# A change to a kernel

A Trainium2 kernel in raw Bass. Each change is traced through the code before it is run; then its result is given, and at the end why.

## The inputs

From the reference program:

~~~python
kernel_name = 'mk_prb_d1_jaxref_r8_7be27f'
_drawn_inputs = setup_inputs
def setup_inputs(seed: int=0):
    np.random.seed(seed)
    _w = jnp.asarray
    def _L0_attn_setup():
        import jax, jax.numpy as jnp
        import numpy as np
        N, L, D_IN, H, HD, D_OUT = (4, 256, 128, 16, 64, 128)
        DIM = H * HD
        key = jax.random.key(seed)
        ks = jax.random.split(key, 5)
        s_in = 1.0 / np.sqrt(D_IN)
        s_d = 1.0 / np.sqrt(DIM)
        return {'data': jax.random.normal(ks[0], (N, L, D_IN), jnp.float32), 'W_qkv': jax.random.uniform(ks[1], (D_IN, 3 * DIM), jnp.float32, -s_in, s_in), 'b_qkv': jax.random.uniform(ks[2], (3 * DIM,), jnp.float32, -s_in, s_in), 'W_out': jax.random.uniform(ks[3], (DIM, D_OUT), jnp.float32, -s_d, s_d), 'b_out': jax.random.uniform(ks[4], (D_OUT,), jnp.float32, -s_d, s_d)}
    _L0_attn_in = _L0_attn_setup()
    def _L0_ffn_setup():
        import jax, jax.numpy as jnp
        import numpy as np
        from jax import lax
        T, B, I, M, O = (32, 64, 128, 128, 128)
        def _xavier(key, shape):
            fan_out, fan_in = shape
            limit = float(np.sqrt(6.0 / (fan_in + fan_out)))
            return jax.random.uniform(key, shape, jnp.float32, -limit, limit)
        key = jax.random.key(seed)
        ks = jax.random.split(key, 9)
        x = jax.random.normal(ks[0], (T, B, I), jnp.float32)
        return {'x': x, 'wf': _xavier(ks[1], (M, I)), 'uf': _xavier(ks[2], (M, M)), 'bf': jnp.zeros((M,), jnp.float32), 'wi': _xavier(ks[3], (M, I)), 'ui': _xavier(ks[4], (M, M)), 'bi': jnp.zeros((M,), jnp.float32), 'wc': _xavier(ks[5], (M, I)), 'uc': _xavier(ks[6], (M, M)), 'bc': jnp.zeros((M,), jnp.float32), 'wo': _xavier(ks[7], (O, I)), 'uo': _xavier(ks[8], (O, M)), 'bo': jnp.zeros((O,), jnp.float32), 'in_c': jnp.zeros((M,), jnp.float32)}
    _L0_ffn_in = _L0_ffn_setup()
    _d = {'L0_attn_data': _L0_attn_in['data'], 'L0_attn_W_qkv': _L0_attn_in['W_qkv'], 'L0_attn_b_qkv': _L0_attn_in['b_qkv'], 'L0_attn_W_out': _L0_attn_in['W_out'], 'L0_attn_b_out': _L0_attn_in['b_out'], 'L0_ffn_wf': _L0_ffn_in['wf'], 'L0_ffn_uf': _L0_ffn_in['uf'], 'L0_ffn_bf': _L0_ffn_in['bf'], 'L0_ffn_wi': _L0_ffn_in['wi'], 'L0_ffn_ui': _L0_ffn_in['ui'], 'L0_ffn_bi': _L0_ffn_in['bi'], 'L0_ffn_wc': _L0_ffn_in['wc'], 'L0_ffn_uc': _L0_ffn_in['uc'], 'L0_ffn_bc': _L0_ffn_in['bc'], 'L0_ffn_wo': _L0_ffn_in['wo'], 'L0_ffn_uo': _L0_ffn_in['uo'], 'L0_ffn_bo': _L0_ffn_in['bo'], 'L0_ffn_in_c': _L0_ffn_in['in_c']}
    _x0 = _d['L0_attn_data']
    _d['L0_attn_data'] = jax.random.normal(jax.random.fold_in(jax.random.key(seed), 1), (8, 512, 128), dtype=_x0.dtype)
    del _x0
    return _d
def setup_inputs(seed=0):
    import zlib
    import numpy as np
    out = dict(_drawn_inputs(seed))
    spreads = {'L0_ffn_bf': (0.0, 0.736),
     'L0_ffn_bi': (0.0, 0.698),
     'L0_ffn_bc': (0.0, 0.1),
     'L0_ffn_bo': (0.0, 0.1),
     'L0_ffn_in_c': (0.0, 0.8)}
    factors = {'L0_attn_W_qkv': 3.775, 'L0_attn_b_out': 3.666}
    for name, (base, spread) in spreads.items():
        noise = np.random.default_rng([zlib.crc32(name.encode()), seed]).standard_normal(out[name].shape)
        drawn = base * np.exp(spread * noise) if base else spread * noise
        out[name] = jnp.asarray(drawn.astype(out[name].dtype))
    for name, factor in factors.items():
        out[name] = (out[name] * factor).astype(out[name].dtype)
    return out
~~~

## The kernel

This version passes the check below. Parts that the changes do not touch are left out, as marked.

~~~python
import concourse.bass as bass
from concourse import mybir
from contextlib import ExitStack
def build_block(nc, data, W_qkv, b_qkv, W_out, b_out, wf, uf, bf, wi, ui, bi, wc, uc, bc, wo, uo, bo, in_c, out):
    f32 = mybir.dt.float32
    f32r = mybir.dt.float32r
    ALU = mybir.AluOpType
    ACT = mybir.ActivationFunctionType
    AX = mybir.AxisListType
    P = 128
    N, L, D = data.shape
    DIM = W_qkv.shape[1] // 3
    PAIRS = DIM // P
    HD = P // 2
    TB = L // P
    SCALE = float(HD) ** -0.5
# ... lines 17 to 21 left out
    OWN = [slice(0, HD), slice(HD, P)]
    AUX = [slice(0, 1), slice(HD, HD + 1)]
    data_t = data.rearrange("n (b p) d -> p n b d", p=P)
# ... lines 25 to 29 left out
    with ctx:
        def sb(name, shape, dt=f32):
            return ctx.enter_context(nc.sbuf_tensor(name, shape, dt))
        def sem(name):
            return ctx.enter_context(nc.semaphore(name))
        ident = sb("ident", [P, P])
        ones = sb("ones", [P, HD])
        bcol = sb("bcol", [P, 32])
        bhalf = sb("bhalf", [P, 2])
        bfin = sb("bfin", [P, 1])
        probs = sb("probs", [P, 2, 2, TB, L])
        XH = sb("XH", [P, 2, L], f32r)
        XL = sb("XL", [P, 2, L], f32r)
        WH = sb("WH", [P, 3 * DIM], f32r)
        WL = sb("WL", [P, 3 * DIM], f32r)
# ... lines 45 to 47 left out
        VALL = sb("VALL", [P, TB, DIM])
# ... lines 49 to 54 left out
        MROW = sb("MROW", [P, 2, 2, L], f32r)
# ... lines 56 to 67 left out
        RES = sb("RES", [P, TB, D])
        XN = sb("XN", [P, 3, TB, D])
# ... lines 70 to 76 left out
        TT = sb("TT", [P, 2, 32])
        epst = sb("epst", [P, 1])
        spare = sb("spare", [P, 2])
        stats = sb("stats", [P, N, TB, 6])
        std = sb("std", [P, N, TB])
        mv = sb("mv", [P, N, TB, 2])
        rstd = sb("rstd", [P, N, TB])
# ... lines 84 to 86 left out
        def x_raw(n):
            if n < 3:
                return XN[:, n, :, :]
            return (blocks_of(OT[:, :]), blocks_of(TG[:, :]), RES[:, :, :], blocks_of(U[:, 2, :]),
                    blocks_of(U[:, 3, :]))[n - 3]
        x_store = nc.dram_tensor("x_store", [N, 2, P, L], f32, kind="Internal").ap()
        W_raw = probs[:, 0, :, :, :].rearrange("p a b l -> p (a b l)")[:, 0:3 * DIM]
# ... lines 94 to 99 left out
        st = ctx.enter_context(nc.psum_tensor("st", [P, 2, 2, L], f32))
        mx = ctx.enter_context(nc.psum_tensor("mx", [P, 2, L], f32))
        pv = ctx.enter_context(nc.psum_tensor("pv", [P, L], f32))
        misc = ctx.enter_context(nc.psum_tensor("misc", [P, L], f32))
        first_v = [pv[:, :], misc[:, :], pv[:, :], misc[:, :]]
        first_q = [st[:, 0, 0, :], st[:, 1, 0, :], pv[:, :], st[:, 0, 0, :]]
        first_k = [st[:, 0, 1, :], st[:, 1, 1, :], misc[:, :], st[:, 0, 1, :]]
        folded = st[:, 0, 0, 0:1]
        q_banks, k_banks = [st[:, 0, 0, :], st[:, 1, 0, :]], [st[:, 0, 1, :], st[:, 1, 1, :]]
        value_banks = [pv[:, :], misc[:, :]]
        GATES = (1, 0, 2)
        gate_banks = [misc[:, :], mx[:, 0, :], mx[:, 1, :]]
        def x_bank(n):
            return pv[:, :] if n else mx[:, 0, :]
        w_banks = [pv[:, :], misc[:, :]]
# ... lines 115 to 121 stand in the diff
                                                             sem("bias_fold"), sem("bias_fin"))
        gw_tr, gw_raw, gw_hi, gw_lo = sem("gw_tr"), sem("gw_raw"), sem("gw_hi"), sem("gw_lo")
# ... lines 124 to 130 stand in the diff
            sem("h_done"), sem("ht_done"))
        q_done, k_done, v_done, den_done, o_done, tr_done = (
            sem("q_done"), sem("k_done"), sem("v_done"), sem("den_done"), sem("o_done"), sem("tr_done"))
        st_done, mx_done, pv_done = sem("st_done"), sem("mx_done"), sem("pv_done")
        v_evac, q_hi, k_hi, exp_done, pv_evac, o_evac = (
            sem("v_evac"), sem("q_hi"), sem("k_hi"), sem("exp_done"),
            sem("pv_evac"), sem("o_evac"))
        q_lo, k_lo, red_done, tt_done, den_used, r16_done, rd_done, out_done = (
            sem("q_lo"), sem("k_lo"), sem("red_done"), sem("tt_done"), sem("den_used"), sem("r16_done"),
            sem("rd_done"), sem("out_done"))
        sum_part, sum_done, norm_done, last_norm = sem("sum_part"), sem("sum_done"), sem("norm_done"), sem("last_norm")
        d_m, d_r = [sem("d_m_even"), sem("d_m_odd")], sem("d_r")
        out_turned = sem("out_turned")
        wo_hi, wo_lo, ah_done, al_done = sem("wo_hi"), sem("wo_lo"), sem("ah_done"), sem("al_done")
        ld_again = [sem("ld_again6"), sem("ld_again7")]
        d_store, d_last, d_first = [sem("d_store_even"), sem("d_store_odd")], sem("d_last"), sem("d_first")
        early_in, early_turned, early_done, early_out = sem("early_in"), sem("early_turned"), sem("early_done"), sem("early_out")
        four_done, four_turned, four_inverted = sem("four_done"), sem("four_turned"), sem("four_inverted")
        d_xs, d_res, out_rows = sem("d_xs"), sem("d_res"), sem("out_rows")
        def wait(eng, s, value):
            if not (isinstance(value, int) and value <= 0):
                eng.wait_ge(s, value)
        def fours(n, j):
            return STRETCHES * n + j + 1
        def joined(s):
            return U[:, s % 4, :]
        def placed(n, s):
            return (STRETCHES * n + s // 2 + 1) * 64
        def cell_step(n, j):
            return STRETCHES * n + j if isinstance(n, int) and n < 2 else N
        def batches(eng, step):
            step(0, True, False)
            step(1, False, False)
# ... lines 164 to 183 stand in the diff
                sp.dma_start(x_store[n, 1, :, :], XL[:, n % 2, :].bitcast(f32)).then_inc(d_store[n % 2], 16)
            def load_x(n, hi, lo, landed):
                for i in range(2):
                    if not isinstance(n, int) or n % 2 == i:
                        sp.wait_ge(d_store[i], 32 * (n // 2 + 1) if isinstance(n, int) else 32 * (N // 2))
                sp.dma_start(hi.bitcast(f32), x_store[n, 0, :, :]).then_inc(landed, 16)
                sp.dma_start(lo.bitcast(f32), x_store[n, 1, :, :]).then_inc(landed, 16)
            def spread_divisors(n, j):
                sp.wait_ge(four_inverted, fours(n, j) - 1)
                sp.sem_inc(passed_sp, 1)
                for a in range(2):
                    for to, of, count in ((0, 0, 32), (32, 0, 64), (96, 32, 32)):
                        sp.dma_start(RX[to:to + count, a, :],
                                     R4[HD * a + of:HD * a + of + count, :]).then_inc(d_r, 16)
            def place_max(t, s):
# ... lines 199 to 215 stand in the diff
                        for i in range(2):
                            sp.wait_ge(xn_done, TB * (4 + i))
                            sp.dma_start(x_later[i], data_t[:, 6 + i, :, :]).then_inc(ld_again[i], 16)
                    if 0 < cell_step(n, j) < N:
                        store_x(cell_step(n, j))
                    if not (first and j == 0):
                        spread_divisors(n, j)
                    if j == 0 and cell_step(n, j) == N:
                        sp.wait_ge(state_done, N + 1)
                        if last:
                            load_x(0, XH[:, 1, :], XL[:, 1, :], d_first)
                        load_x(n - 1, XH[:, 0, :], XL[:, 0, :], d_last)
                    if cell_step(n, j) == 4:
                        sp.wait_ge(xn_done, TB * 6)
# ... lines 230 to 232 left out
                    if not (last and j == 3):
                        place_max(8 * n + 2 * j + 2, 2 * j + 2)
# ... lines 235 to 241 left out
                    if j == 1 and not last:
# ... lines 243 to 246 left out
                        load_x(n + 1, XSH[:, :], XSL[:, :], d_xs)
                    if not (last and j == 3):
                        place_max(8 * n + 2 * j + 3, 2 * j + 3)
# ... lines 250 to 258 left out
            sp.dma_start(RES[:, :, :], data_t[:, N - 1, :, :]).then_inc(d_res, 16)
# ... lines 260 to 262 left out
            sp.wait_ge(early_out, 64)
        @block.gpsimd
        def _(pool):
            nc.gpsimd.memset(ident[:, :], 0.0).then_inc(id0, 1)
            pool.wait_ge(id0, 1)
            nc.gpsimd.affine_select(out=ident[:, :], in_=ident[:, :], compare_op=ALU.not_equal, fill=1.0, base=0,
                                    pattern=[[-1, P]], channel_multiplier=1).then_inc(id1, 1)
            nc.gpsimd.memset(ones[:, :], 1.0).then_inc(ones_set, 1)
            pool.wait_ge(ones_set, 1)
            nc.gpsimd.memset(MROW[:, :, :].bitcast(f32), 0.0).then_inc(pads_set, 1)
            nc.gpsimd.memset(ONEROW[:, :].bitcast(f32), 0.0).then_inc(pads_set, 1)
            pool.wait_ge(pads_set, 2)
            nc.gpsimd.memset(NM[:, :, :], 0.0).then_inc(pads_nm, 1)
            for h in range(2):
# ... lines 277 to 285 stand in the diff
                if n >= 6:
                    pool.wait_ge(ld_again[n - 6], 16)
                source = x_raw(n) if n < 6 else x_later[n - 6]
                for b in range(TB):
                    nc.gpsimd.tensor_scalar(XN[:, n % 3, b, :], source[:, b, :], mv[:, n, b, 0:1], rstd[:, n, b:b + 1],
                                            ALU.subtract, ALU.mult).then_inc(xn_done, 1)
            def lo_gates(k):
                pool.wait_ge(gw_raw, k + 1)
                pool.wait_ge(gw_hi, k + 1)
                nc.gpsimd.tensor_tensor(gwL[:, 4 * k:4 * k + 4, :], gw_half[k], gwH[:, 4 * k:4 * k + 4, :],
# ... lines 296 to 301 stand in the diff
            def normalise(t, s):
                pool.wait_ge(rd_done, t + 1)
                pool.wait_ge(pv_evac, t + 1)
                nc.gpsimd.tensor_tensor(joined(s), joined(s), RD[:, s % 2, :], ALU.mult).then_inc(norm_done, 1)
            def lo_out(t, s):
                pool.wait_ge(ah_done, t + 1)
                nc.gpsimd.tensor_tensor(AL[:, s % PAIRS, :], joined(s), AH[:, s % PAIRS, :],
                                        ALU.subtract).then_inc(al_done, 1)
            def first_sum(n, j, t, s):
                pool.wait_ge(exp_done, 4 * t + 2)
                wait(pool, four_done, fours(n, j) - 1)
                e = probs[:, s % 2, :, :, :]
                nc.gpsimd.tensor_tensor(PSUMK[:, s % 2, :, :], e[:, :, 0, :], e[:, :, 1, :], ALU.add).then_inc(sum_part, 1)
            def second_sum(t, s):
# ... lines 316 to 324 left out
            def step(n, first, last):
                for j in range(STRETCHES):
# ... lines 327 to 341 left out
                    if first and j == 0:
                        pool.wait_ge(wo_hi, 1)
                        nc.gpsimd.tensor_tensor(WOL[:, :, :], WO[:, :, :], WOH[:, :, :], ALU.subtract).then_inc(wo_lo, 1)
            batches(pool, step)
        @block.scalar
        def _(act):
            act.dma_start(brow[0:3 * PAIRS, :], b_qkv.rearrange("(c r) -> c r", r=P)).then_inc(ld_b, 16)
            for i, v in enumerate((b_out, bf, bi, bc, bo, in_c)):
                act.dma_start(brow[B_OUT + i:B_OUT + i + 1, :], v.rearrange("(a r) -> a r", a=1)).then_inc(ld_b, 16)
            act.wait_ge(eps_set, 1)
            nc.scalar.activation(spare[:, 0:1], epst[:, :], ACT.Sqrt)
            def deviation(n0, n1):
                act.wait_ge(bn_done, TB * n1)
                nc.scalar.activation(std[:, n0:n1, :], mv[:, n0:n1, :, 1], ACT.Sqrt, bias=epst[:, :]).then_inc(std_done, 1)
            def hi_x(n):
                act.wait_ge(xt_done, n + 1)
                if n >= 2:
                    act.wait_ge(d_store[n % 2], 32 * (n // 2))
# ... lines 360 to 367 stand in the diff
                if g == 2:
                    act.wait_ge(state_done, r + 1)
                nc.scalar.activation(tg[:, :] if g == 2 else gate_banks[k], gate_banks[k], ACT.Tanh,
                                     bias=bcol[:, B_C:B_C + 1] if g == 2 else bhalf[:, g:g + 1],
                                     scale=1.0 if g == 2 else 0.5).then_inc(t_done, 1)
            def hi_state(r):
                act.wait_ge(state_done, r + 1)
                nc.scalar.copy(DH[:, :], state[:, :]).then_inc(state_hi, 1)
            def tanh_h(count, out=OT):
                act.wait_ge(h_done, count)
                nc.scalar.activation(out[:, :], misc[:, :], ACT.Tanh, bias=bcol[:, B_O:B_O + 1]).then_inc(ht_done, 1)
            def hi_q(t, s, source):
                act.wait_ge(q_done, t + 1)
                wait(act, st_done, 4 * t - 12)
                nc.scalar.activation(QH[:, s % 4, :], source, ACT.Identity,
                                     bias=bcol[:, s % PAIRS:s % PAIRS + 1]).then_inc(q_hi, 1)
            def hi_k(t, s, source):
                act.wait_ge(k_done, t + 1)
                wait(act, st_done, 4 * t - 12)
                nc.scalar.activation(KH[:, s % 4, :], source, ACT.Identity,
                                     bias=bcol[:, PAIRS + s % PAIRS:PAIRS + s % PAIRS + 1]).then_inc(k_hi, 1)
            def evac_v(projected, half, tb, source):
                act.wait_ge(v_done, projected)
                nc.scalar.copy(VALL[:, tb, half * L:(half + 1) * L], source).then_inc(v_evac, 1)
            def evac_pv(t, s):
                act.wait_ge(pv_done, t + 1)
                wait(act, al_done, t - 3)
                if isinstance(t, int) and t == 2:
                    act.wait_ge(bn_done, TB * N)
                nc.scalar.copy(joined(s), value_banks[s % 2]).then_inc(pv_evac, 1)
            def hi_out(n, t, s):
# ... lines 399 to 401 left out
                nc.scalar.copy(AH[:, s % PAIRS, :], joined(s)).then_inc(ah_done, 1)
# ... lines 403 to 405 left out
                    wait(act, pv_done, t - 1)
                    wait(act, sum_done, t - 1)
                nc.scalar.activation(probs[:, s % 2, :, u, :], st[:, u % 2, :, :], ACT.Exp,
                                     scale=SCALE).then_inc(exp_done, 1)
            def hi_gates(k):
                act.wait_ge(gw_tr, k + 1)
                nc.scalar.mul(gw_half[k], w_banks[k].rearrange("p (w m) -> p w m", m=P),
                              0.5 if k else 1.0).then_inc(gw_raw, 1)
                nc.scalar.mul(gwH[:, 4 * k:4 * k + 4, :], w_banks[k].rearrange("p (w m) -> p w m", m=P),
                              0.5 if k else 1.0).then_inc(gw_hi, 1)
            deviation(0, 1)
            hi_weights(0)
            hi_x(0)
# ... lines 419 to 437 stand in the diff
                    evac_v(6 + t, 1 if j < 2 else 0, 2 * (j % 2) + k, value_banks[k])
            def step(n, first, last):
                for j in range(STRETCHES):
                    s, t, r = 2 * j, 8 * n + 2 * j, cell_step(n, j)
                    ahead = not (last and j >= 2)
                    if not (first and j == 0):
                        evac_pv(t - 1, s - 1)
                    if not (first and j < 2):
                        hi_out(n, t - 3, s - 3)
                    if first and j == 0:
                        hi_q(2, 2, first_q[2])
                    exps(t, s, 0)
                    if first and j == 0:
                        hi_k(2, 2, first_k[2])
                    for u in range(1, TB):
                        exps(t, s, u)
                    if first and j == 0:
                        hi_q(3, 3, first_q[3])
                        hi_k(3, 3, first_k[3])
                        evac_values(t, j)
                        act.wait_ge(gw_lo, 2)
                    for u in range(TB):
                        exps(t + 1, s + 1, u)
                    if ahead:
                        if not (first and j == 0):
                            evac_values(t, j)
                        for k in range(2):
                            hi_q(t + 4 + k, s + 4 + k, q_banks[k])
                            hi_k(t + 4 + k, s + 4 + k, k_banks[k])
# ... lines 467 to 476 left out
                    if last and j == 2:
                        act.wait_ge(out_turned, N - 1)
                        tanh_h(N)
                    evac_pv(t, s)
                    if first and j == 0:
                        act.wait_ge(ld_wo, 16)
                        nc.scalar.copy(WOH[:, :, :], WO[:, :, :]).then_inc(wo_hi, 1)
                    elif not (last and j == 3):
                        hi_out(n, t - 2, s - 2)
                    if first and j == 1:
                        deviation(3, N)
            batches(act, step)
        @block.vector
# ... lines 490 to 496 stand in the diff
                for b in range(TB):
                    dve.wait_ge(bn_part, TB * n + b + 1)
                    nc.vector.bn_aggr(mv[:, n, b, :], stats[:, n, b, :]).then_inc(bn_done, 1)
            def moments(n):
                spread(n)
                aggregate(n)
            def half_moments(n, half):
                spread(n, (2 * half, 2 * half + 1))
                if half:
                    aggregate(n)
            def invert(k, n0, n1):
                dve.wait_ge(std_done, k + 1)
                nc.vector.reciprocal(rstd[:, n0:n1, :], std[:, n0:n1, :]).then_inc(rstd_done, 1)
            def standardise(n):
                dve.wait_ge(rstd_done, 1)
                for b in range(TB):
# ... lines 513 to 521 stand in the diff
            def lo_state(r):
                dve.wait_ge(state_hi, r + 1)
                nc.vector.tensor_tensor(DL[:, :], state[:, :], DH[:, :], ALU.subtract).then_inc(state_lo, 1)
            def forget(r):
                dve.wait_ge(t_done, 3 * r + 2)
                dve.wait_ge(state_done, r + 1)
                nc.vector.scalar_tensor_tensor(mx[:, 0, :], mx[:, 0, :], 1.0, state[:, :], ALU.add, ALU.mult).then_inc(ab_done, 1)
            def admit(r):
                dve.wait_ge(t_done, 3 * r + 3)
                nc.vector.scalar_tensor_tensor(tg[:, :], misc[:, :], 1.0, tg[:, :], ALU.add, ALU.mult).then_inc(ab_done, 1)
            def update(r):
                dve.wait_ge(ab_done, 2 * r + 2)
                nc.vector.scalar_tensor_tensor(state[:, :], mx[:, 0, :], 0.5, tg[:, :], ALU.mult, ALU.add).then_inc(state_done, 1)
            def lo_k(t, s, source):
                dve.wait_ge(k_hi, t + 1)
                nc.vector.scalar_tensor_tensor(KL[:, s % 4, :], source,
                                               bcol[:, PAIRS + s % PAIRS:PAIRS + s % PAIRS + 1],
                                               KH[:, s % 4, :], ALU.add, ALU.subtract).then_inc(k_lo, 1)
            def lo_q(t, s, source):
                dve.wait_ge(q_hi, t + 1)
                nc.vector.scalar_tensor_tensor(QL[:, s % 4, :], source, bcol[:, s % PAIRS:s % PAIRS + 1],
                                               QH[:, s % 4, :], ALU.add, ALU.subtract).then_inc(q_lo, 1)
            def maxima(t, s, b):
                if b == 0:
                    wait(dve, tt_done, t - 1)
                dve.wait_ge(mx_done, 4 * t + b + 1)
                nc.vector.tensor_reduce(NM[:, s % 2, 0:2 * TB].rearrange("p (h b) -> p h b", h=2)[:, :, b],
                                        mx[:, :, :], AX.X, ALU.max, negate=True).then_inc(red_done, 1)
            def turn_max(n, t, s):
                dve.wait_ge(red_done, 4 * t + 4)
                wait(dve, d_m[s % 2], placed(n, s) - 64)
                nc.vector.transpose(TT[:, s % 2, :], NM[:, s % 2, :]).then_inc(tt_done, 1)
            def divisors(t, s, source, count):
                r = RD[:, s % 2, :]
                dve.wait_ge(den_done, count)
                wait(dve, norm_done, t - 1)
                nc.vector.transpose(r, source).then_inc(den_used, 1)
                dve.wait_ge(den_used, count)
                nc.vector.reciprocal(R16[:, :], r.rearrange("p (c j) -> p c j", j=32)[:, :, 0]).then_inc(r16_done, 1)
                dve.wait_ge(r16_done, count)
# ... lines 562 to 577 left out
            def join(n, last=False):
                dve.wait_ge(o_done, n + 1)
                if isinstance(n, int) and n == 0:
                    dve.wait_ge(xn_done, TB * 7)
                    nc.vector.tensor_scalar(OT[:, :], mx[:, 1, :], bfin[:, :], None, ALU.add).then_inc(o_evac, 1)
                else:
                    dve.wait_ge(ht_done, n + 1 if isinstance(n, int) else n)
                    nc.vector.scalar_tensor_tensor(OT[:, :], (mx[:, 0, :] if last else mx[:, 1, :]), bfin[:, :], OT[:, :], ALU.add,
                                                   ALU.add).then_inc(o_evac, 1)
            def turn_out(n):
                dve.wait_ge(o_evac, n + 1)
                if isinstance(n, int) and n == 0:
                    dve.wait_ge(xn_done, TB * N)
                nc.vector.transpose(turned, OT[:, :]).then_inc(out_turned, 1)
            def finish(n):
                dve.wait_ge(out_turned, n + 1)
                dve.wait_ge(d_res, 64 * n + 64)
                nc.vector.tensor_tensor(resid, turned.rearrange("p (j c) -> p j c", c=32), resid, ALU.add).then_inc(out_done, 1)
            def add_early():
                dve.wait_ge(ht_done, N - 2)
                nc.vector.transpose(turned, tg[:, :]).then_inc(early_turned, 1)
                dve.wait_ge(early_turned, 1)
                dve.wait_ge(early_in, 64)
                nc.vector.tensor_tensor(early, turned.rearrange("p (j c) -> p j c", c=32), early, ALU.add).then_inc(early_done, 1)
# ... lines 602 to 614 stand in the diff
            lo_q(0, 0, first_q[0])
            maxima(0, 0, 1)
            lo_k(0, 0, first_k[0])
            maxima(0, 0, 2)
            invert(1, 1, 3)
            lo_q(1, 1, first_q[1])
            maxima(0, 0, 3)
            turn_max(0, 0, 0)
            lo_k(1, 1, first_k[1])
            maxima(1, 1, 0)
            dve.wait_ge(bias_fold, 1)
            nc.vector.tensor_tensor(bfin[:, :], folded, bcol[:, B_OUT:B_OUT + 1], ALU.add).then_inc(bias_fin, 1)
            maxima(1, 1, 1)
            lo_state(0)
            maxima(1, 1, 2)
            lo_q(2, 2, first_q[2])
            maxima(1, 1, 3)
            turn_max(0, 1, 1)
            lo_k(2, 2, first_k[2])
            def step(n, first, last):
                for j in range(STRETCHES):
# ... lines 636 to 640 left out
                    if first and j == 0:
                        maxima(2, 2, 0)
                        lo_q(3, 3, first_q[3])
                        lo_k(3, 3, first_k[3])
                        maxima(2, 2, 1)
                        moments(3)
# ... lines 647 to 649 left out
                    elif coming:
                        for b in range(TB):
# ... lines 652 to 655 left out
                    if coming:
                        for b in range(TB):
# ... lines 658 to 686 left out
                    if last and j == 3:
                        for k in range(2):
                            normalise(t - 2 + k, s - 2 + k)
                        divisors(t, s, mx[:, 1, :], 1)
# ... lines 691 to 705 left out
        def _(pe):
# ... lines 707 to 711 left out
            def turn_x(n):
                pe.wait_ge(xn_done, TB * n + TB)
                for b in range(TB):
                    last = nc.tensor.transpose(x_bank(n)[:, b * P:(b + 1) * P], XN[:, n % 3, b, :], ident[:, :])
# ... lines 716 to 725 left out
            def project(n, s, column, done, dst):
                nn = n + s // PAIRS
                c = slice(column + (s % PAIRS) * P, column + (s % PAIRS) * P + P)
                product(dst[:, :], [(WH[:, c], XH[:, nn % 2, :]), (WL[:, c], XH[:, nn % 2, :]),
                                     (WH[:, c], XL[:, nn % 2, :])]).then_inc(done, 1)
# ... lines 731 to 742 left out
            def project_pair(s, k, t, slots):
                groups = []
                for column, dst in ((0, q_banks[k]), (DIM, k_banks[k])):
                    c = slice(column + (s % PAIRS) * P, column + (s % PAIRS) * P + P)
                    groups.append((dst, [(WH[:, c], XSH), (WL[:, c], XSH), (WH[:, c], XSL)]))
# ... lines 748 to 752 left out
            def project_values(t, j, slots, staged):
                half, tb = 1 if j < 2 else 0, 2 * (j % 2)
                c = slice(2 * DIM + half * L, 2 * DIM + (half + 1) * L)
                groups = []
                for k in range(2):
                    b = slice((tb + k) * P, (tb + k + 1) * P)
                    groups.append((value_banks[k], [(XSH[:, b], WH[:, c]), (XSL[:, b], WH[:, c]), (XSH[:, b], WL[:, c])]))
                if 0 in slots:
                    wait(pe, pv_evac, t)
                    if j == 2:
                        pe.wait_ge(d_xs, staged)
# ... lines 764 to 766 left out
            def project_v(half, tb, hi=XSH, lo=XSL, dst=misc):
                c = slice(2 * DIM + half * L, 2 * DIM + (half + 1) * L)
                b = slice(tb * P, (tb + 1) * P)
                product(dst[:, :], [(hi[:, b], WH[:, c]), (lo[:, b], WH[:, c]),
                                    (hi[:, b], WL[:, c])]).then_inc(v_done, 1)
            def score_maxima(t, s, b):
                if b == 0:
                    pe.wait_ge(q_hi, t + 1)
                    pe.wait_ge(k_hi, t + 1)
                wait(pe, red_done, 4 * t + b)
                for h in range(2):
                    last = nc.tensor.matmul(mx[:, h, :], QH[OWN[h], s % 4, b * P:(b + 1) * P], KH[OWN[h], s % 4, :],
                                            start=True, stop=True)
                last.then_inc(mx_done, 1)
            def scores(n, t, s, u, parts=range(4)):
                b = slice(u * P, (u + 1) * P)
# ... lines 783 to 785 left out
                for i in parts:
# ... lines 787 to 791 left out
                    else:
                        if u == 0:
                            pe.wait_ge(d_m[s % 2], placed(n, s))
                        for h in range(2):
                            last = nc.tensor.matmul(st[:, u % 2, h, :], ONEROW[OWN[h], :], MROW[OWN[h], s // 2 % 2, s % 2, :],
                                                    start=False, stop=True)
                        last.then_inc(st_done, 1)
            def values(n, t, s, blocks=range(TB)):
                for kb in blocks:
                    for h in range(2):
                        last = nc.tensor.matmul(value_banks[s % 2][OWN[h], :],
                                                VALL[:, kb, s * P + h * HD:s * P + (h + 1) * HD],
                                                probs[:, s % 2, h, kb, :], start=(kb == 0), stop=(kb == TB - 1))
                    if kb == TB - 1:
# ... lines 806 to 831 left out
                    last.then_inc(o_done, 1)
            def turn_out(n):
                pe.wait_ge(o_evac, n + 1)
                for b in range(TB):
                    last = nc.tensor.transpose(misc[:, b * P:(b + 1) * P], OT[:, b * P:(b + 1) * P], ident[:, :])
                last.then_inc(tr_done, 1)
            def turn_gates(k):
                pe.wait_ge(ld_w, 16 * 8)
                for i in range(4):
                    last = nc.tensor.transpose(w_banks[k][:, i * P:(i + 1) * P], w_raw[:, 4 * k + i, :], ident[:, :])
                last.then_inc(gw_tr, 1)
            def fold(pairs):
                for c in pairs:
                    last = nc.tensor.matmul(folded, WO[:, c, :], bcol[:, B_V + c:B_V + c + 1], start=(c == 0),
# ... lines 846 to 854 stand in the diff
            pe.wait_ge(wl_done[1], 1)
            project(0, 0, DIM, k_done, first_k[0])
# ... lines 857 to 882 stand in the diff
                    if k == 1:
                        pe.wait_ge(red_done, evacuated)
                    recurrence(GATES[k], XH[:, r % 2, :], XL[:, r % 2, :], gate_done, r, gate_banks[k])
            def step(n, first, last):
                for j in range(STRETCHES):
                    s, t, r = 2 * j, 8 * n + 2 * j, cell_step(n, j)
                    ahead = not (last and j >= 2)
                    coming = not (last and j == 3)
                    if first and j == 0:
                        score_maxima(1, 1, 0)
                        fold((5, 6, 7))
                        pe.wait_ge(q_lo, 2)
                        pe.wait_ge(k_lo, 2)
                        scores(0, 0, 0, 1, (0, 1, 2))
                        score_maxima(1, 1, 1)
                        pe.wait_ge(bias_fin, 1)
# ... lines 899 to 910 stand in the diff
                        scores(0, 0, 0, 3)
                        score_maxima(2, 2, 0)
                        pe.wait_ge(exp_done, 3)
                        project(0, 3, 0, q_done, first_q[3])
# ... lines 915 to 920 stand in the diff
                        pe.wait_ge(q_lo, 4)
                        pe.wait_ge(k_lo, 4)
                        scores(0, 1, 1, 0)
                        score_maxima(2, 2, 2)
                        scores(0, 1, 1, 1)
                        score_maxima(2, 2, 3)
                        scores(0, 1, 1, 2)
                        scores(0, 1, 1, 3, (0, 1))
                        score_maxima(3, 3, 0)
                        scores(0, 1, 1, 3, (2, 3))
                    elif coming:
                        if not first and j == 2:
                            pe.wait_ge(o_evac, n)
                        pe.wait_ge(state_done, r + 1)
                        score_maxima(t + 2, s + 2, 0)
# ... lines 936 to 941 left out
                    else:
# ... lines 943 to 945 left out
                        if coming:
                            score_maxima(t + 2, s + 2, 1)
# ... lines 948 to 951 left out
                        if coming:
                            score_maxima(t + 2, s + 2, 2)
# ... lines 954 to 957 left out
                        if coming:
                            score_maxima(t + 2, s + 2, 3)
# ... lines 960 to 963 left out
                        if coming:
                            score_maxima(t + 3, s + 3, 0)
# ... lines 966 to 969 left out
                        if coming:
                            score_maxima(t + 3, s + 3, 1)
                    if first and j == 0:
                        project_pair(s + 4, 0, t, (0, 1, 2))
                        score_maxima(t + 3, s + 3, 1)
                        project_pair(s + 5, 1, t, (0, 1, 2))
                        project_pair(s + 4, 0, t, (3, 4, 5))
                        score_maxima(t + 3, s + 3, 2)
                        project_pair(s + 5, 1, t, (3, 4, 5))
                        score_maxima(t + 3, s + 3, 3)
                    elif ahead:
# ... lines 981 to 983 left out
                        score_maxima(t + 3, s + 3, 2)
# ... lines 985 to 987 left out
                        score_maxima(t + 3, s + 3, 3)
# ... lines 989 to 995 left out
                    if j == 1 and not first:
# ... lines 997 to 1003 left out
                        project_out(mx[:, 1, :])
# ... lines 1005 to 1016 left out
                    if last and j == 3:
                        pe.wait_ge(pv_evac, t)
                        pe.wait_ge(al_done, 8 * N - 4)
                        project_out(mx[:, 0, :], range(PAIRS - 4))
                        pe.wait_ge(norm_done, 8 * N - 2)
                        project_whole(mx[:, 0, :], range(PAIRS - 4, PAIRS - 2))
# ... lines 1023 to 1031 left out
                    if coming and not ahead:
                        score_maxima(t + 3, s + 3, 2)
                    values(n, t, s, (2, 3))
                    if coming and not ahead:
                        score_maxima(t + 3, s + 3, 3)
                    if not coming:
                        sums(t, s, mx[:, 1, :])
# ... lines 1039 to 1056 left out
            project_whole(mx[:, 0, :], (PAIRS - 2,))
            pe.wait_ge(last_norm, 1)
            project_whole(mx[:, 0, :], (PAIRS - 1,))
# ... lines 1060 to 1079 left out
~~~

## The check

Each version is built for the chip and then run in the instruction-level simulator with its race detector on. The run must end, and the outputs must be finite and agree with the reference within bounds. A version can fail by a data race, a semaphore race, a deadlock, NaN or inf, wrong values, a read of memory that it has not written, or a refusal by the build. The simulator fills memory that was never written with NaN and refuses most reads of bytes that still belong to an earlier tile. The race detector takes semaphore waits and drains, with what follows from them, as order. Queue order serves between TensorE's matmuls and transposes, except in the row-tile case below; on another engine it does not order a compute instruction's write after an earlier compute instruction's read, whatever the distance. It also counts as data races, when nothing orders them, two engines on one PSUM bank and 32-partition quadrant, reads included; two matmuls from different row tiles of one tiling mode into one bank and quadrant; and two Pool instructions in which different Q7 cores both read or both write the same 16 partitions, the cores being counted from each operand's start partition. A wait on an engine's compute instruction covers its earlier compute instructions. Most reads of SBUF or PSUM bytes last written under another tensor's name are refused, padding included.

## Change 1, to the kernel above

~~~diff
--- before.py
+++ after.py
@@ -115,7 +115,7 @@
         passed_sp = sem("passed_sp")
         ld_x0 = sem("ld_x0")
         ld_b, ld_w, ld_wo = sem("ld_b"), sem("ld_w"), sem("ld_wo")
-        ld_x = [sem("ld_x12"), sem("ld_x34"), sem("ld_x57")]
+        ld_x = [sem("ld_x1"), sem("ld_x2"), sem("ld_x34"), sem("ld_x57")]
         ld_W = [sem("ld_Wq"), sem("ld_Wk"), sem("ld_Wv")]
         id0, id1, ones_set, pads_set, pads_nm, eps_set = sem("id0"), sem("id1"), sem("ones_set"), sem("pads_set"), sem("pads_nm"), sem("eps_set")
         bias_tr, bias_col, bias_half, bias_fold, bias_fin = (sem("bias_tr"), sem("bias_col"), sem("bias_half"),
@@ -124,7 +124,7 @@
         bn_part, bn_done, std_done, rstd_done, xn_done, xt_done, xh_done, xl_done = (
             sem("bn_part"), sem("bn_done"), sem("std_done"), sem("rstd_done"), sem("xn_done"), sem("xt_done"),
             sem("xh_done"), sem("xl_done"))
-        wh_done, wl_done = sem("wh_done"), [sem("wl_q"), sem("wl_k"), sem("wl_v")]
+        wh_done, wl_done = sem("wh_done"), [sem("wl_q"), sem("wl_k"), sem("wl_v"), sem("wl_q_rest"), sem("wl_k_rest")]
         v_half, p_half = sem("v_half"), sem("p_half")
         state_done, state_hi, state_lo, gate_done, t_done, ab_done, h_done, ht_done = (
             sem("state_done"), sem("state_hi"), sem("state_lo"), sem("gate_done"), sem("t_done"), sem("ab_done"),
@@ -164,20 +164,22 @@
             with eng.Fori(2, N - 1) as n:
                 step(n, False, False)
             step(N - 1, False, True)
+        PARTS = [slice(0, 2 * P), slice(DIM, DIM + 2 * P), slice(2 * DIM, 3 * DIM), slice(2 * P, DIM),
+                 slice(DIM + 2 * P, 2 * DIM)]
+        ROUNDED = (1, 2, 3, 4, 5)
         STANDARDISED = {(0, 0): 2, (2, 0): 3, (2, 1): 4, (3, 0): 5, (3, 1): 6, (4, 0): 7}
         block = ctx.enter_context(nc.Block())
         @block.sync
         def _(sp):
             sp.dma_start(XN[:, 0, :, :], data_t[:, 0, :, :]).then_inc(ld_x0, 16)
-            for i in range(2):
-                sp.dma_start(W_raw[:, i * DIM:(i + 1) * DIM], W_qkv[:, i * DIM:(i + 1) * DIM]).then_inc(ld_W[i], 16)
-            sp.dma_start(XN[:, 1:3, :, :], data_t[:, 1:3, :, :]).then_inc(ld_x[0], 16)
+            sp.dma_start(W_raw[:, 0:DIM], W_qkv[:, 0:DIM]).then_inc(ld_W[0], 16)
+            sp.dma_start(XN[:, 1, :, :], data_t[:, 1, :, :]).then_inc(ld_x[0], 16)
+            sp.dma_start(W_raw[:, DIM:2 * DIM], W_qkv[:, DIM:2 * DIM]).then_inc(ld_W[1], 16)
+            sp.dma_start(XN[:, 2, :, :], data_t[:, 2, :, :]).then_inc(ld_x[1], 16)
             sp.dma_start(W_raw[:, 2 * DIM:3 * DIM], W_qkv[:, 2 * DIM:3 * DIM]).then_inc(ld_W[2], 16)
             for i, w in enumerate((wf, wi, wc, wo, uf, ui, uc, uo)):
                 sp.dma_start(w_raw[:, i, :], w).then_inc(ld_w, 16)
             sp.dma_start(WO[:, :, :], Wo_v).then_inc(ld_wo, 16)
-            for n in range(3, N):
-                sp.dma_start(x_raw(n), data_t[:, n, :, :]).then_inc(ld_x[1 if n < 5 else 2], 16)
             def store_x(n):
                 sp.wait_ge(xl_done, n + 1)
                 sp.dma_start(x_store[n, 0, :, :], XH[:, n % 2, :].bitcast(f32)).then_inc(d_store[n % 2], 16)
@@ -199,17 +201,22 @@
                 sp.wait_ge(tt_done, t + 1)
                 wait(sp, st_done, 4 * t - 8 - 4 * (s % 2))
                 sp.sem_inc(passed_sp, 1)
+                for g in range(4):
+                    place_block(s, g)
+            def place_block(s, g):
                 to = MROW[0:HD + 1:HD, s // 2 % 2, s % 2, :].bitcast(f32).rearrange("p (b g i) -> p b g i", b=TB, g=4)
-                for g in range(4):
-                    of = 32 * g
-                    sp.dma_start(to[:, :, g, :], TT[of:of + 2 * TB, s % 2, :]).then_inc(d_m[s % 2], 16)
+                sp.dma_start(to[:, :, g, :], TT[32 * g:32 * g + 2 * TB, s % 2, :]).then_inc(d_m[s % 2], 16)
             sp.wait_ge(xl_done, 1)
             sp.dma_start(XSH[:, :].bitcast(f32), XH[:, 0, :].bitcast(f32)).then_inc(d_xs, 16)
             sp.dma_start(XSL[:, :].bitcast(f32), XL[:, 0, :].bitcast(f32)).then_inc(d_xs, 16)
+            sp.wait_ge(pads_set, 4)
+            sp.wait_ge(tt_done, 1)
+            for g in range(2):
+                place_block(0, g)
+            place_max(1, 1)
+            for n in range(3, N):
+                sp.dma_start(x_raw(n), data_t[:, n, :, :]).then_inc(ld_x[2 if n < 5 else 3], 16)
             store_x(0)
-            sp.wait_ge(pads_set, 4)
-            place_max(0, 0)
-            place_max(1, 1)
             def step(n, first, last):
                 for j in range(STRETCHES):
                     if cell_step(n, j) == 3:
@@ -277,9 +284,9 @@
                 nc.gpsimd.memset(ONEROW[AUX[h], :].bitcast(f32), 1.0).then_inc(pads_set, 1)
                 pool.wait_ge(pads_set, 3 + h)
             def lo_weights(i):
-                pool.wait_ge(wh_done, i + 1)
-                nc.gpsimd.tensor_tensor(WL[:, i * DIM:(i + 1) * DIM], W_raw[:, i * DIM:(i + 1) * DIM],
-                                        WH[:, i * DIM:(i + 1) * DIM], ALU.subtract).then_inc(wl_done[i], 1)
+                pool.wait_ge(wh_done, ROUNDED[i])
+                nc.gpsimd.tensor_tensor(WL[:, PARTS[i]], W_raw[:, PARTS[i]], WH[:, PARTS[i]],
+                                        ALU.subtract).then_inc(wl_done[i], 1)
             def standardise(n):
                 pool.wait_ge(rstd_done, 2 if n < 3 else 3)
                 wait(pool, xt_done, n - 2)
@@ -296,6 +303,8 @@
                                         ALU.subtract).then_inc(gw_lo, 1)
             lo_weights(0)
             lo_weights(2)
+            lo_weights(3)
+            lo_weights(4)
             standardise(1)
             for k in range(2):
                 lo_gates(k)
@@ -360,8 +369,8 @@
                     act.wait_ge(state_done, n)
                 nc.scalar.copy(XH[:, n % 2, :], x_bank(n)).then_inc(xh_done, 1)
             def hi_weights(i):
-                act.wait_ge(ld_W[i], 16)
-                nc.scalar.copy(WH[:, i * DIM:(i + 1) * DIM], W_raw[:, i * DIM:(i + 1) * DIM]).then_inc(wh_done, 1)
+                act.wait_ge(ld_W[i % 3], 16)
+                nc.scalar.copy(WH[:, PARTS[i]], W_raw[:, PARTS[i]]).then_inc(wh_done, 1)
             def tanh_gate(r, k):
                 g = GATES[k]
                 act.wait_ge(gate_done, 3 * r + k + 1)
@@ -419,19 +428,28 @@
             act.wait_ge(bias_tr, 1)
             nc.scalar.copy(bcol[:, 0:BIASES], misc[:, 0:BIASES]).then_inc(bias_col, 1)
             hi_weights(1)
+            act.wait_ge(bias_col, 1)
+            hi_q(0, 0, first_q[0])
+            hi_k(0, 0, first_k[0])
             hi_weights(2)
+            hi_q(1, 1, first_q[1])
+            hi_k(1, 1, first_k[1])
             hi_state(0)
-            for s in range(2):
-                hi_q(s, s, first_q[s])
-                hi_k(s, s, first_k[s])
             deviation(1, 3)
+            hi_weights(3)
+            hi_weights(4)
             for tb in range(TB):
                 evac_v(tb + 1, 0, tb, first_v[tb])
+            act.wait_ge(pads_set, 4)
+            act.wait_ge(tt_done, 1)
+            for g in range(2, 4):
+                to = MROW[0:HD + 1:HD, 0, 0, :].bitcast(f32).rearrange("p (b g i) -> p b g i", b=TB, g=4)
+                act.dma_start(to[:, :, g, :], TT[32 * g:32 * g + 2 * TB, 0, :]).then_inc(d_m[0], 16)
             for k in range(2):
                 hi_gates(k)
             nc.scalar.activation(spare[:, 1:2], epst[:, :], ACT.Exp)
             act.wait_ge(bias_half, 1)
-            for i in range(3):
+            for i in range(5):
                 act.wait_ge(wl_done[i], 1)
             def evac_values(t, j):
                 for k in range(2):
@@ -490,7 +508,7 @@
         def _(dve):
             nc.vector.memset(epst[:, :], EPS).then_inc(eps_set, 1)
             def spread(n, blocks=range(TB)):
-                dve.wait_ge(ld_x[(n - 1) // 2 if n < 5 else 2] if n else ld_x0, 16 if n < 3 else 32 if n < 5 else 48)
+                dve.wait_ge(ld_x[n - 1 if n < 3 else 2 if n < 5 else 3] if n else ld_x0, 16 if n < 3 else 32 if n < 5 else 48)
                 for b in blocks:
                     nc.vector.bn_stats(stats[:, n, b, :], x_raw(n)[:, b, :]).then_inc(bn_part, 1)
             def aggregate(n):
@@ -513,9 +531,9 @@
                     nc.vector.tensor_scalar(XN[:, n % 3, b, :], x_raw(n)[:, b, :], mv[:, n, b, 0:1], rstd[:, n, b:b + 1],
                                             ALU.subtract, ALU.mult).then_inc(xn_done, 1)
             def lo_weights(i):
-                dve.wait_ge(wh_done, i + 1)
-                nc.vector.tensor_tensor(WL[:, i * DIM:(i + 1) * DIM], W_raw[:, i * DIM:(i + 1) * DIM],
-                                        WH[:, i * DIM:(i + 1) * DIM], ALU.subtract).then_inc(wl_done[i], 1)
+                dve.wait_ge(wh_done, ROUNDED[i])
+                nc.vector.tensor_tensor(WL[:, PARTS[i]], W_raw[:, PARTS[i]], WH[:, PARTS[i]],
+                                        ALU.subtract).then_inc(wl_done[i], 1)
             def lo_x(n):
                 dve.wait_ge(xh_done, n + 1)
                 nc.vector.tensor_tensor(XL[:, n % 2, :], x_bank(n), XH[:, n % 2, :], ALU.subtract).then_inc(xl_done, 1)
@@ -602,13 +620,13 @@
             moments(0)
             invert(0, 0, 1)
             standardise(0)
+            moments(1)
             lo_x(0)
             lo_weights(1)
             dve.wait_ge(bias_col, 1)
             nc.vector.tensor_scalar(bhalf[:, :], bcol[:, B_F:B_F + 2], 0.5, None, ALU.mult).then_inc(bias_half, 1)
             nc.vector.tensor_scalar(state[:, :], bcol[:, IN_C:IN_C + 1].to_broadcast([P, L]), 2.0, None,
                                     ALU.mult).then_inc(state_done, 1)
-            moments(1)
             moments(2)
             dve.wait_ge(pads_nm, 1)
             maxima(0, 0, 0)
@@ -846,9 +864,14 @@
                                             stop=(c == PAIRS - 1))
                 if c == PAIRS - 1:
                     last.then_inc(bias_fold, 1)
+            def keep_busy(count):
+                for i in range(count):
+                    nc.tensor.matmul(mx[:, 1, 0:P], ident[:, :], ident[:, :], start=True, stop=True)
+            keep_busy(11)
             turn_x(0)
             pe.wait_ge(ld_b, 16 * 7)
             nc.tensor.transpose(misc[:, 0:BIASES], brow[0:BIASES, :], ident[0:BIASES, 0:BIASES]).then_inc(bias_tr, 1)
+            keep_busy(5)
             pe.wait_ge(xl_done, 1)
             pe.wait_ge(wl_done[0], 1)
             project(0, 0, 0, q_done, first_q[0])
@@ -857,26 +880,25 @@
             project(0, 1, 0, q_done, first_q[1])
             score_maxima(0, 0, 0)
             project(0, 1, DIM, k_done, first_k[1])
+            score_maxima(0, 0, 1)
             pe.wait_ge(wl_done[2], 1)
             pe.wait_ge(bias_col, 1)
             project_v(0, 0, XH[:, 0, :], XL[:, 0, :], first_v[0])
-            score_maxima(0, 0, 1)
+            score_maxima(0, 0, 2)
             project_v(0, 1, XH[:, 0, :], XL[:, 0, :], first_v[1])
             pe.wait_ge(ld_wo, 16)
             pe.wait_ge(q_lo, 1)
             fold((0, 1))
-            score_maxima(0, 0, 2)
+            score_maxima(0, 0, 3)
             for tb in range(2, TB):
                 pe.wait_ge(v_evac, tb - 1)
                 project_v(0, tb, XH[:, 0, :], XL[:, 0, :], first_v[tb])
-            score_maxima(0, 0, 3)
             for k in range(2):
                 pe.wait_ge(v_evac, 3 + k)
                 turn_gates(k)
             fold((2, 3, 4))
             pe.wait_ge(ones_set, 1)
             pe.wait_ge(pads_set, 4)
-            pe.wait_ge(d_xs, 32)
             def gates(r, evacuated, which=range(3)):
                 pe.wait_ge(xl_done, r + 1)
                 for k in which:
@@ -899,12 +921,14 @@
                         scores(0, 0, 0, 0, (0, 1, 2))
                         pe.wait_ge(gw_raw, 1)
                         pe.wait_ge(gw_hi, 1)
+                        pe.wait_ge(wl_done[3], 1)
                         project(0, 2, 0, q_done, first_q[2])
                         score_maxima(1, 1, 2)
                         scores(0, 0, 0, 0, (3,))
                         scores(0, 0, 0, 1, (3,))
                         pe.wait_ge(gw_raw, 2)
                         pe.wait_ge(gw_hi, 2)
+                        pe.wait_ge(wl_done[4], 1)
                         project(0, 2, DIM, k_done, first_k[2])
                         score_maxima(1, 1, 3)
                         scores(0, 0, 0, 2)
@@ -915,6 +939,7 @@
                         project(0, 3, DIM, k_done, first_k[3])
                         pe.wait_ge(q_lo, 3)
                         pe.wait_ge(k_lo, 3)
+                        pe.wait_ge(d_xs, 32)
                         project_values(0, 0, (0, 1, 2), 64)
                         score_maxima(2, 2, 1)
                         project_values(0, 0, (3, 4, 5), 0)
~~~

### Trace

1. Diff, in order.
- `ld_x` grows from three to four semaphores; `wl_done` from three to five.
- `PARTS`, `ROUNDED`: WH/WL in five slices: 0:256, 1024:1280, 2048:3072, 256:1024, 1280:2048.
- SP: x1 and x2 load separately, interleaved with W; loads of x3..x7 move after `place_max(1, 1)`. The first placing is split: g=0,1 on SP, g=2,3 on ACT, all into `d_m[0]`.
- Pool: `lo_weights` by part, order 0, 2, 3, 4.
- ACT: `hi_weights` by part; `hi_q`/`hi_k` of 0 and 1 move up; two DMAs added; five `wl_done` waits.
- DVE: `spread` index, `lo_weights` by part, `moments(1)` earlier.
- PE: `keep_busy` into `mx[:, 1, 0:P]`, `score_maxima(0,0,1..3)` earlier, `d_xs` wait later, `wl_done[3]`, `wl_done[4]` waits.

2. Load semaphores. `spread`: n=1 uses `ld_x[0]` at 16; n=2 uses `ld_x[1]` at 16; n=3,4 use `ld_x[2]` at 32; n=5..7 use `ld_x[3]` at 48. SP increments `ld_x[2 if n < 5 else 3]`: two DMAs and three DMAs, so 32 and 48. Each wait needs every increment of its semaphore, so none can pass early.

3. Does the late load of x3..x7 meet other users of OT, TG, RES, U2, U3? In the old text these loads carried no wait, so their bytes could not hold an earlier value that anything needed. Writers after them: `evac_pv` of t=2 goes to U2 and waits `bn_done >= TB * N`, which needs all `bn_stats`, which need these loads; t=0 and t=1 go to U0 and U1. `join` for n=0 waits `xn_done >= TB * 7`, which covers OT. Later readers come through `rstd_done` 3. SP reaches the loads after `tt_done` 2, produced by `turn_max(0, 1, 1)`, which DVE runs before `moments(3)`. No cycle there.

4. Weight slices. ACT rounds in order 0,1,2,3,4, so `wh_done` is 1..5, as `ROUNDED` says. `ld_W[i % 3]`: part 3 uses the Q load, part 4 the K load. Coverage: Q 256+768, K 256+768, V 1024; total 3072, no overlap. Pool writes parts 0,2,3,4 and DVE part 1, each with its own semaphore.

5. Does PE read a slice too soon? `project` with s=0,1 reads columns 0:256 and 1024:1280, behind `wl_done[0]` and `wl_done[1]`. `project_v` reads part 2, behind `wl_done[2]`. `project(0, 2, 0, ...)` reads 256:384, behind the new `wl_done[3]`; `project(0, 2, DIM, ...)` reads 1280:1408, behind `wl_done[4]`. s=3 and `project_pair` (columns from 512) follow those waits. A `wl_done` also implies the WH write, since its producer waited on `wh_done`.

6. W_raw lies in `probs[:, 0]`, which the first `exps` overwrite. ACT now waits on all five `wl_done` before them; those cover the Pool and DVE reads and, through `wh_done`, ACT's own reads.

7. `hi_q(0, 0)` moved up reads bcol, written by ACT itself. `act.wait_ge(bias_col, 1)` stands just in front, so the same-engine read is ordered. Its source `st[:, 0, 0, :]` is behind `q_done` 1; `lo_q` waits `q_hi`, so ACT and DVE do not share the bank. `fold((0, 1))` writes that bank after `q_lo` 1, with `q_hi` 1 already waited for by `score_maxima(0,0,0)`.

8. Deadlock by hand. ACT: parts 0 and 1 precede `hi_q(0,0)`/`hi_k(0,0)`; PE needs `xl_done` 1, `wl_done[0]`, `wl_done[1]`, all from earlier work. PE then runs project(0,1,0), `score_maxima(0,0,0)` (needs `q_hi`, `k_hi` 1), project(0,1,DIM), `score_maxima(0,0,1)` (needs `red_done` 1). DVE reaches `maxima(0,0,0)` after `moments(2)`, which needs only a load and no PE work. PE waits `wl_done[2]`; ACT's part 2 comes after `hi_k(0,0)`, before `hi_q(1,1)`. DVE `invert(1, 1, 3)` needs `deviation(1, 3)`, which follows `hi_k(1,1)` and `hi_state(0)`, both already fed. PE `score_maxima(0,0,3)` needs `red_done` 3, met before the `invert`. It closes without a cycle.

9. ACT's wait for `tt_done` 1 follows four `evac_v`. `turn_max(0,0,0)` needs `maxima(0,0,3)`, whose matmul now precedes `project_v` 2 and 3; it does not wait on anything later in ACT. The four evacuations need `v_done` 1..4, with PE waiting only on `v_evac` 1 and 2 between. ACT then reaches its DMAs, then `hi_gates`.

10. `d_m[0]` is now raised by two queues. PE waits for `placed(0, 0)` = 64 = 2×16 + 2×16, so all four DMAs are needed. Can a later increment fill it? `place_max(2, 2)` waits `tt_done` 3, and `turn_max(0,2,2)` first waits `d_m[0] >= placed(0,2) - 64` = 64. That also guards TT from overwriting. The Trainium skill (DMA page) warns that two in-flight DMAs on one semaphore can meet an intermediate count; here only the full sum is waited for. MROW blocks g are disjoint, and both queues wait `pads_set` 4, after the memset and the ones. ACT is an HWDGE issuer on that page, so the DMA is legal, with the old shapes (2,4,32 against 8,32).

11. `place_max(0, 0)` also carried one `passed_sp` increment, now gone. No printed line waits on `passed_sp`; an unseen waiter cannot be judged.

12. `keep_busy` writes bank `mx[:, 1, :]`. During it ACT and DVE read `x_bank(0)` = `mx[:, 0, :]`, a different bank. The next writer of bank 1 is `score_maxima` on the same engine; the PSUM page says PSUM writes land in issue order. Nobody reads the result; `start=True` each time. ident: a wait on `id1` is not printed for PE, but `turn_x(0)` already needed ident and prints only an `xn_done` wait; the place left for it is the omitted lines opening the PE block, ahead of `keep_busy`.

13. `d_xs` wait moved. Between the old place and the new, PE prints only `project` on XH, scores, maxima and fold; XSH is first read by `project_values(0, 0, ...)` right after the wait. Does XH[:, 0] lose protection from `hi_x(2)` during the SP copy? `hi_x(2)` waits `xt_done` 3, and no `turn_x` stands in the printed stretch ahead of the wait, so PE has passed `d_xs` 32 first.

14. `moments(1)` early: DVE waits `ld_x[0]`; `bn_part` and `bn_done` still grow in order n=0,1,2, and `lo_x(0)` is only delayed.

15. Forecast: no fault found. The riskiest new access is the ACT half of the MROW placing; `pads_set` 4, `tt_done` 1 and the full 64 on `d_m[0]` close it. What remains is in unprinted lines: the ident wait and any reader of `passed_sp`. A pass is expected.

Verdict before the run: it passes the check (chance of passing: 86 in 100).

### Result

The version passed the check. It also gave the right result on a Trainium2 chip.

## Why change 1 passed

A near version failed with a data race:

~~~text
RaceCondition: Single-core race (core 0)
READ(bcol) without proper synchronization with prior op WRITE(bcol) which is Activation instruction #12, but this READ is only synchronized with Activation instructions through #11.
Prior Instruction I-1298 : ACT TensorCopy wait:S[bias_tr]>=1 out=[dt.float32@bcol_set:[[32, 128], [1, 30]]] in=[dt.float32@misc_set:[[512, 128], [1, 30]]]  update:S[bias_col]++1
Current Instruction I-1302 : ACT Activation wait:S[q_done]>=1 out=[dt.float32r@QH_set:[[2048, 128], [1, 512]]] in=[dt.float32@st_set:[[2048, 128], [1, 512]], dt.float32@bcol_set:[[32, 128], [1, 1]], 1, 0] func=ActivationFunctionType.Identity  update:S[q_hi]++1
~~~

From that version to this one:

~~~diff
--- before.py
+++ after.py
@@ -429,4 +429,5 @@
             nc.scalar.copy(bcol[:, 0:BIASES], misc[:, 0:BIASES]).then_inc(bias_col, 1)
             hi_weights(1)
+            act.wait_ge(bias_col, 1)
             hi_q(0, 0, first_q[0])
             hi_k(0, 0, first_k[0])
~~~

The easiest break is in ACT's own stream. `hi_q(0, 0, first_q[0])` reads `bcol` as its bias, and an earlier ACT copy wrote `bcol` with `bias_col`.

Before the change `hi_state(0)` stood in front. It waits for `state_done`, which DVE raises after `dve.wait_ge(bias_col, 1)`, so the copy was ordered through DVE. The change moves `hi_q` and `hi_k` ahead of `hi_state(0)` and loses that path. `act.wait_ge(bias_col, 1)` replaces it.

The near version lacks that one line. Its message names the pair: I-1298, the copy into `bcol` (Activation instruction #12), and I-1302, which writes `QH`. I-1302 is ordered only through #11, likely `hi_x(0)`'s copy. Its wait, `q_done` 1, comes from `project(0, 0, 0, ...)`, which PE runs before `pe.wait_ge(wl_done[1], 1)` and before its own `bias_col` wait. `hi_weights(1)` lies between, but queue position is not a semaphore order.

The rule, from the stated check and the message, is that an ACT read of an earlier ACT write needs a wait or a drain that covers the write. The Trainium skill's VectorE page likewise says queue order alone does not make a same-engine read-after-write safe there; no chip run of the near version is shown.

The trace in hindsight. The forecast was right. Step 7 decided it: it found the moved read of `bcol` and quoted the wait in front, though not that `hi_state(0)` had given the order before.

Step 9 is false in "with PE waiting only on `v_evac` 1 and 2 between". Between its first and fourth `project_v`, PE also waits for `red_done` 2 and 3, `ld_wo` 16 and `q_lo` 1. All are fed by work ahead of the evacuations, so no cycle follows.

Step 12 (the `ident` wait) rested on left-out lines, and step 11 left `passed_sp` open for unseen waiters. The simulator's pass settles both for the checker. Step 15 ranked the `MROW` placing as riskiest; the near run shows a fault at `bcol`, and no run is shown that breaks the placing.

To carry over. When instructions are moved earlier on one engine, list the waits they move ahead of, and check whether one of those was what ordered a read of that engine's own earlier write.
